# Moving the release of gathered edge groups from the vector engine to the tensor engine, across the heavy, block-end, mixing and light rounds

A Trainium2 kernel in raw Bass, reviewed for correctness before it was run.

## The reference

~~~python
import numpy as np
import jax
import jax.numpy as jnp
def _softmax(x, axis=-1):
    return jax.nn.softmax(x, axis=axis)
def _gelu(x):
    return jax.nn.gelu(x, approximate=True)
def _silu(x):
    return jax.nn.silu(x)
def _sigmoid(x):
    return jax.nn.sigmoid(x)
def _layernorm(x, axis=-1, eps=1e-05):
    m = jnp.mean(x, axis=axis, keepdims=True)
    v = jnp.var(x, axis=axis, keepdims=True)
    return (x - m) / jnp.sqrt(v + eps)
def _scatter_add(tgt, idx, src, axis=0):
    return tgt.at[idx].add(src)
def _segment_sum(src, seg, n):
    return jax.ops.segment_sum(src, seg, n)
kernel_name = 'mk_gps_d1_gnn_r8_d618f6'
def setup_inputs(seed: int=0):
    np.random.seed(seed)
    _w = jnp.asarray
    def _rec_inputs():
        import jax
        import jax.numpy as jnp
        _gk = jax.random.key(seed)
        x = -0.0003713 + 1 * jax.random.normal(jax.random.fold_in(_gk, 1), (6250, 256), jnp.float32)
        src = jax.random.randint(jax.random.fold_in(_gk, 2), (200000,), 0, 6250, jnp.int32)
        dst = jnp.minimum((6250 * jax.random.uniform(jax.random.fold_in(_gk, 3), (200000,)) ** 2.0).astype(jnp.int32), 49999)
        _o = jnp.argsort(dst, stable=True)
        src = src[_o]
        dst = dst[_o]
        edge_weight = jax.random.uniform(jax.random.fold_in(_gk, 12), (200000,), jnp.float32, 0.0, 0.999999)
        return (x, src, dst, edge_weight)
    x, src, dst, edge_weight = _rec_inputs()
    def _L0_gnn_setup():
        import jax, jax.numpy as jnp
        import numpy as np
        N_NODES = 6250
        N_EDGES = 100000
        D_IN = 256
        D_OUT = 256
        key = jax.random.key(seed)
        ks = jax.random.split(key, 7)
        stdv = 1.0 / np.sqrt(D_OUT)
        x = jax.random.normal(ks[0], (N_NODES, D_IN), dtype=jnp.float32)
        edge_src = jax.random.randint(ks[1], (N_EDGES,), 0, N_NODES, dtype=jnp.int32)
        edge_dst = jax.random.randint(ks[2], (N_EDGES,), 0, N_NODES, dtype=jnp.int32)
        edge_weight = jax.random.uniform(ks[3], (N_EDGES,), dtype=jnp.float32)
        W_self = jax.random.uniform(ks[4], (D_IN, D_OUT), minval=-stdv, maxval=stdv, dtype=jnp.float32)
        W_neighbor = jax.random.uniform(ks[5], (D_IN, D_OUT), minval=-stdv, maxval=stdv, dtype=jnp.float32)
        bias = jax.random.uniform(ks[6], (D_OUT,), minval=-stdv, maxval=stdv, dtype=jnp.float32)
        return {'x': x, 'edge_src': edge_src, 'edge_dst': edge_dst, 'edge_weight': edge_weight, 'W_self': W_self, 'W_neighbor': W_neighbor, 'bias': bias}
    _L0_gnn_all = _L0_gnn_setup()
    _L0_gnn_in = {k: v for k, v in _L0_gnn_all.items() if k in ('W_self', 'W_neighbor', 'bias')}
    del _L0_gnn_all
    def _L0_mix_setup():
        import jax, jax.numpy as jnp
        import numpy as np
        HEADS, DIM_HEAD = (8, 64)
        EPS = 1e-05
        def instance_norm(t):
            mu = jnp.mean(t, axis=-1, keepdims=True)
            var = jnp.mean((t - mu) ** 2, axis=-1, keepdims=True)
            return (t - mu) * jax.lax.rsqrt(var + EPS)
        key = jax.random.key(seed)
        k1, k2, k3, k4 = jax.random.split(key, 4)
        B, N, D = (8, 1024, 256)
        inner = HEADS * DIM_HEAD
        x = jax.random.normal(k1, (B, N, D), jnp.float32)
        w_qkv = jax.random.normal(k2, (3 * inner, D), jnp.float32) / np.sqrt(D).astype(np.float32)
        w_out = jax.random.normal(k3, (D, inner), jnp.float32) / np.sqrt(inner).astype(np.float32)
        b_out = 0.01 * jax.random.normal(k4, (D,), jnp.float32)
        return {'x': x, 'w_qkv': w_qkv, 'w_out': w_out, 'b_out': b_out}
    _L0_mix_all = _L0_mix_setup()
    _L0_mix_in = {k: v for k, v in _L0_mix_all.items() if k in ('w_qkv', 'w_out', 'b_out')}
    del _L0_mix_all
    def _L0_ffn_setup():
        import jax, jax.numpy as jnp
        import numpy as np
        B, S, D, H, E, K = (8, 1024, 256, 1024, 8, 2)
        key = jax.random.key(seed)
        ks = jax.random.split(key, 7)
        s_in = 1.0 / np.sqrt(D)
        s_hid = 1.0 / np.sqrt(H)
        return {'x': jax.random.normal(ks[0], (B, S, D), dtype=jnp.float32), 'Wg': jax.random.uniform(ks[1], (E, D), jnp.float32, -s_in, s_in), 'bg': jax.random.uniform(ks[2], (E,), jnp.float32, -s_in, s_in), 'W1': jax.random.uniform(ks[3], (E, H, D), jnp.float32, -s_in, s_in), 'b1': jax.random.uniform(ks[4], (E, H), jnp.float32, -s_in, s_in), 'W2': jax.random.uniform(ks[5], (E, D, H), jnp.float32, -s_hid, s_hid), 'b2': jax.random.uniform(ks[6], (E, D), jnp.float32, -s_hid, s_hid)}
    _L0_ffn_all = _L0_ffn_setup()
    _L0_ffn_in = {k: v for k, v in _L0_ffn_all.items() if k in ('Wg', 'bg', 'W1', 'b1', 'W2', 'b2')}
    del _L0_ffn_all
    return {'x': x, 'src': src, 'dst': dst, 'edge_weight': edge_weight, 'L0_gnn_W_self': _L0_gnn_in['W_self'], 'L0_gnn_W_neighbor': _L0_gnn_in['W_neighbor'], 'L0_gnn_bias': _L0_gnn_in['bias'], 'L0_mix_w_qkv': _L0_mix_in['w_qkv'], 'L0_mix_w_out': _L0_mix_in['w_out'], 'L0_mix_b_out': _L0_mix_in['b_out'], 'L0_ffn_Wg': _L0_ffn_in['Wg'], 'L0_ffn_bg': _L0_ffn_in['bg'], 'L0_ffn_W1': _L0_ffn_in['W1'], 'L0_ffn_b1': _L0_ffn_in['b1'], 'L0_ffn_W2': _L0_ffn_in['W2'], 'L0_ffn_b2': _L0_ffn_in['b2']}
def reference(x, src, dst, edge_weight, L0_gnn_W_self, L0_gnn_W_neighbor, L0_gnn_bias, L0_mix_w_qkv, L0_mix_w_out, L0_mix_b_out, L0_ffn_Wg, L0_ffn_bg, L0_ffn_W1, L0_ffn_b1, L0_ffn_W2, L0_ffn_b2):
    import jax
    import jax.numpy as jnp
    def _L0_gnn_ref(x, edge_src, edge_dst, edge_weight, W_self, W_neighbor, bias):
        import jax, jax.numpy as jnp
        import numpy as np
        N_NODES = 6250
        N_EDGES = 100000
        D_IN = 256
        D_OUT = 256
        act_self = x @ W_self
        support = x @ W_neighbor
        gathered = support[edge_src] * edge_weight[:, None]
        act_neighbor = jax.ops.segment_sum(gathered, edge_dst, num_segments=N_NODES)
        return act_self + act_neighbor + bias
    def _L0_mix_ref(x, w_qkv, w_out, b_out):
        import jax, jax.numpy as jnp
        import numpy as np
        HEADS, DIM_HEAD = (8, 64)
        EPS = 1e-05
        def instance_norm(t):
            mu = jnp.mean(t, axis=-1, keepdims=True)
            var = jnp.mean((t - mu) ** 2, axis=-1, keepdims=True)
            return (t - mu) * jax.lax.rsqrt(var + EPS)
        B, N, _ = x.shape
        H, Dh = (HEADS, DIM_HEAD)
        qkv = jnp.einsum('bnd,ed->bne', x, w_qkv)
        q, k, v = jnp.split(qkv, 3, axis=-1)
        def to_heads(t):
            return t.reshape(B, N, H, Dh).transpose(0, 2, 1, 3)
        q, k, v = (to_heads(q), to_heads(k), to_heads(v))
        k = instance_norm(k)
        v = instance_norm(v)
        dots = jnp.einsum('bhnd,bhne->bhde', k, v)
        out = jnp.einsum('bhnd,bhde->bhne', q, dots) / N
        out = out.transpose(0, 2, 1, 3).reshape(B, N, H * Dh)
        return jnp.einsum('bne,de->bnd', out, w_out) + b_out
    def _L0_ffn_ref(x, Wg, bg, W1, b1, W2, b2):
        import jax, jax.numpy as jnp
        import numpy as np
        B, S, D, H, E, K = (8, 1024, 256, 1024, 8, 2)
        gate_scores = jnp.einsum('bsd,ed->bse', x, Wg) + bg
        topk_scores, topk_idx = jax.lax.top_k(gate_scores, K)
        topk_probs = jax.nn.softmax(topk_scores, axis=-1)
        combine = jnp.sum(topk_probs[..., None] * jax.nn.one_hot(topk_idx, E, dtype=x.dtype), axis=-2)
        out = jnp.zeros_like(x)
        for e in range(E):
            h = jax.nn.relu(jnp.einsum('bsd,hd->bsh', x, W1[e]) + b1[e])
            y = jnp.einsum('bsh,dh->bsd', h, W2[e]) + b2[e]
            out = out + combine[..., e:e + 1] * y
        return out
    xn = _layernorm(x, axis=-1)
    x = x + _L0_gnn_ref(xn, src, dst, edge_weight, L0_gnn_W_self, L0_gnn_W_neighbor, L0_gnn_bias) + _L0_mix_ref(xn[None], L0_mix_w_qkv, L0_mix_w_out, L0_mix_b_out)[0]
    x = x + _L0_ffn_ref(_layernorm(x, axis=-1)[None], L0_ffn_Wg, L0_ffn_bg, L0_ffn_W1, L0_ffn_b1, L0_ffn_W2, L0_ffn_b2)[0]
    return x
_drawn_inputs = setup_inputs
def setup_inputs(seed=0):
    import zlib
    import numpy as np
    out = dict(_drawn_inputs(seed))
    spreads = {}
    factors = {'L0_gnn_bias': 3.005,
     'L0_mix_b_out': 8.0,
     'L0_ffn_bg': 3.778,
     'L0_ffn_b1': 8.0,
     'L0_ffn_b2': 8.0}
    for name, (base, spread) in spreads.items():
        noise = np.random.default_rng([zlib.crc32(name.encode()), seed]).standard_normal(out[name].shape)
        drawn = base * np.exp(spread * noise) if base else spread * noise
        out[name] = jnp.asarray(drawn.astype(out[name].dtype))
    for name, factor in factors.items():
        out[name] = (out[name] * factor).astype(out[name].dtype)
    return out
~~~

## The kernel before

This version passed the check below.

Parts that the change does not touch are left out, as marked.

~~~python
import numpy as np
import concourse.bass as bass
from concourse import mybir
from contextlib import ExitStack
F32 = mybir.dt.float32
I32 = mybir.dt.int32
I16 = mybir.dt.int16
BF16 = mybir.dt.bfloat16
ALU = mybir.AluOpType
ACT = mybir.ActivationFunctionType
AX = mybir.AxisListType
P = 128
NODES = 6250
TILES = -(-NODES // P)
ROWS = TILES * P
D = 256
KD = D // P
EDGES = 200000
GT = 8
RING = 4
GROUPS = RING * -(-EDGES // (P * GT * RING))
ECOLS = GROUPS * GT
ROUNDS = GROUPS // RING
HEAVY = 5
WIDE = 4
WINDOWS = HEAVY * P // WIDE
PER_BLOCK = P // WIDE
PER_TURN = 4
TURNS = PER_BLOCK // PER_TURN
STAGES = ((0, 1, ((0, 8, (4,)),), 2), (1, 2, ((0, 4, (4,)), (4, 8, (2, 2))), 2), (2, HEAVY - 1, ((0, 8, (2, 2)),), 2),
          (HEAVY - 1, HEAVY, ((0, 8, (2, 2)),), 1))
KV_STAGES = ((0, HEAVY - 1, 2), (HEAVY - 1, HEAVY, 1))
ROUNDS_MIX = 2
assert all(sum(gs) == RING for _, _, parts, _ in STAGES for _, _, gs in parts)
ROUNDS_HEAVY = sum((b1 - b0) * (sum((j1 - j0) // len(gs) for j0, j1, gs in parts) + 1) for b0, b1, parts, _ in STAGES)
KV_BLOCK = TURNS + 2
RCOLS = TILES * WIDE
UNROLL = 3
SETS = 2
assert RING % SETS == 0
CHUNKP = 98
CHUNKJ = ECOLS // CHUNKP
assert CHUNKP * CHUNKJ == ECOLS
LIGHT_LEAST = ROUNDS_HEAVY + ROUNDS_MIX + 1
MIXED = -(-TILES // (ROUNDS_MIX * RING - 2))
STREAM = 7
BIASED = -(-TILES // HEAVY)
PART = 7
PARTS = TILES // PART
LAG = PART + 2
RING3 = 8
MASK = 2 ** 20 - 1
assert TILES % STREAM == 0 and STREAM == PART and HEAVY * KV_BLOCK == TILES + 1 and BIASED * HEAVY <= TILES + 1
QUAD = 1024
assert WIDE == 4 and QUAD >= TILES * WIDE and QUAD * WINDOWS < 2 ** 24
assert ROUNDS % 2 == 1
HEADS, DH = 8, 64
INNER = HEADS * DH
PAIRS = INNER // P
E, H = 8, 1024
HJ = H // P
TOPK = 2
SLOT_TILES = 2 * -(-((ROWS * TOPK + E * (P - 1)) // P) // 2)
LEAST_TILES = ROWS * TOPK // P
EXPERT = KD * H + HJ * D
KEPT = E * EXPERT - (2 * PAIRS * D + 2 * KD * D + PAIRS * P + PAIRS * D)
FREE_EXPERTS = KEPT // EXPERT
EPS = 1e-5
DEEP = 4
INV = 7
AHEAD = 2
INVS = TOPK * TILES // INV
# ... lines 73 to 126 left out
def graph_layer(nc, x, src, dst, dst_fwd, dst_rev, ew, w_self, w_nb, gnn_bias, w_q, w_kv, w_o, b_out, w_g, b_g, w_1, b_1, w_2, b_2, out):
    ctx = ExitStack()
    with ctx:
        def sb(name, shape, dt=F32):
            return ctx.enter_context(nc.sbuf_tensor(name, shape, dt))
        def ps(name, cols):
            return ctx.enter_context(nc.psum_tensor(name, [P, cols], F32))
        def sem(name):
            return ctx.enter_context(nc.semaphore(name))
        support_d = nc.dram_tensor("support_d", (ROWS, D), F32).ap()
        xnT_d = nc.dram_tensor("xnT_d", (TILES, P, D), F32).ap()
        xn2_d = nc.dram_tensor("xn2_d", (ROWS, D), F32).ap()
# ... lines 139 to 159 left out
        R_ = sb("R_", [P, PER_TURN * UNROLL * RCOLS])
# ... lines 161 to 185 left out
        S = early.take(SETS * GT, P)
        L = early.take(PER_TURN * UNROLL, P)
# ... lines 188 to 201 left out
        G = early.take(RING, GT, D)
        at_A = early.at
        A = early.take(TILES, P)
# ... lines 205 to 241 left out
        R = R_[:, :].rearrange("p (r n) -> p r n", n=RCOLS)
# ... lines 243 to 247 left out
        GH = GROUPS // 2
        psA = [ps(f"psA{i}", 512) for i in range(2)]
        psBB = ctx.enter_context(nc.psum_tensor("psBB", [P, 2, 512], F32))
# ... lines 251 to 256 left out
        def wait_apart(eng, *waits):
            for w, v in waits:
                wait(eng, w, v)
            if any(not isinstance(v, int) for _, v in waits):
                eng.sem_inc(passed, 1)
        def within(v, low, high):
            return nc.s_assert_within(v, low, high, skip_runtime_bounds_check_because="it follows from the tables")
        def loaded(eng, words, *bounds):
# ... lines 265 to 281 left out
        def ends_of(eng, g, n):
            words = counts_of(eng, "first", loaded(eng, gtab[0:1, bass.ds(g * 3, n + 1, 3)]), 1, GROUPS * TILES + 1)
            return [(words[j], words[j + 1]) for j in range(n)]
        def rounds_of(eng, body, end):
            first = 0
            for b0, b1, parts, tiles in STAGES:
# ... lines 288 to 297 left out
                first += (b1 - b0) * per_block
        def windows_of(eng, W, n=PER_TURN, q0=0):
            words = loaded(eng, wtab[0:1, bass.ds(W * 2, 2 * n + 2 * PER_TURN - 1)])
            turns = WINDOWS * ECOLS
# ... lines 302 to 331 left out
        with nc.Block() as block:
# ... lines 333 to 348 left out
            def _(pool):
# ... lines 350 to 366 left out
                nc.gpsimd.iota(index.bitcast(I32), pattern=[[1, RCOLS]], base=0, channel_multiplier=0).then_inc(k_more, 1)
                nc.gpsimd.memset(zeros[:, :], 0.0).then_inc(k_more, 1)
                nc.gpsimd.memset(ones_b[:, :], 1.0).then_inc(k_more, 1)
                nc.gpsimd.memset(acc[:, TILES, :], 0.0).then_inc(k_more, 1)
# ... lines 371 to 418 left out
            def _(dve):
                step = Steps(dve, v1)
                dve.wait_ge(k_done, 9)
                def stats(c):
# ... lines 423 to 427 left out
                    dve.sem_inc(stats1, 1)
                def norms(first, end):
                    for t in range(first, end):
                        if t % PART == 0:
# ... lines 432 to 546 left out
            def _(pe):
# ... lines 548 to 556 left out
                def product(t):
# ... lines 558 to 562 left out
                    last.then_inc(sup_mm, 1)
                def turns(first, end):
                    for t in range(first, end):
                        turn(t)
# ... lines 567 to 581 left out
                pe.wait_ge(lo_ready, 1)
                nc.tensor.matmul(psC[1][:, 0:GROUPS], ones[0:1, :], grow[0:1, 0, :], start=True, stop=True).then_inc(low_row, 1)
                turns(25, 35)
                pe.wait_ge(reach, 1)
# ... lines 586 to 606 left out
        counts, counts_row, tables = (sem(n) for n in ("counts", "counts_row", "tables"))
        abs_ready, cur_ready = ([sem(f"{n}{q}") for q in range(PER_TURN)] for n in ("abs_ready", "cur_ready"))
        next_lanes = sem("next_lanes")
        l_ready, r_ready, lr_used = ([sem(f"{n}{q}") for q in range(PER_TURN)] for n in ("l_ready", "r_ready", "lr_used"))
        evicted, applied, apply_added = (sem(n) for n in ("evicted", "applied", "apply_added"))
        summed = [sem(f"summed{s}") for s in range(2)]
# ... lines 613 to 616 left out
        part = [p[:, 0:2 * RCOLS].rearrange("p (i c) -> p i c", i=2) for p in (psD, psE)]
        mark = [p[:, 2 * RCOLS:2 * RCOLS + 1] for p in (psD, psE)]
        A_quarters = A.rearrange("p h (i l) -> p i h l", i=PER_TURN)
        def odd(v):
            return v - (v >> 1) * 2
        whole = psC[1][:, 0:D]
        quarters = [range(0, 13), range(13, 25), range(25, 37), range(37, TILES)]
        masked, dwo_mm, dwo_ready, m_mm, m_ready = (sem(n) for n in (
            "masked", "dwo_mm", "dwo_ready", "m_mm", "m_ready"))
        v3, v3b = sem("v3"), sem("v3b")
        x1_mm, x1_add = sem("x1_mm"), sem("x1_add")
        mixed = [psC[0], psC[1], psA[0], psA[1], psD, psE]
        late_steps = 0
        with nc.Block() as block:
# ... lines 631 to 667 left out
            def _(pool):
                r0 = pool.value_load(r0tab[0:1, 0:1], min_val=0, max_val=ROUNDS - LIGHT_LEAST)
                HALF = RING * GT // 2
                def take_sources(r, h):
                    nc.gpsimd.tensor_copy(idxs[:, h * HALF:(h + 1) * HALF],
                                          srcs[:, bass.ds(r * (RING * GT) + h * HALF, HALF)]).then_inc(idx_ready, 1)
                def gather_round(i, later):
                    for s in range(RING):
                        if s == 1:
                            if later:
                                wait_apart(pool, (gathered[2], i * (16 * GT)), (gathered[3], i * (16 * GT)))
                            take_sources(within(pool.snap(r0 + i), 0, ROUNDS - 1), 1)
                        if s == 3:
                            wait_apart(pool, (gathered[0], i * (16 * GT) + 16 * GT), (gathered[1], i * (16 * GT) + 16 * GT))
                            take_sources(within(pool.snap(r0 + i + 1), 0, ROUNDS), 0)
                        wait_apart(pool,
                                   (idx_ready, i * 2 + s // 2 + 1),
                                   (group_used, i * RING + s + 1))
                        for t in range(GT):
                            nc.gpsimd.indirect_dma_start(
# ... lines 688 to 690 left out
                take_sources(r0, 0)
                gather_round(0, False)
                rounds = within(pool.snap(pool.snap(ROUNDS - r0) & MASK), LIGHT_LEAST, ROUNDS)
                with pool.Fori(1, rounds) as i:
                    gather_round(i, True)
            @block.scalar
            def _(act):
                act.wait_ge(tables, 1)
                chunks = act.alloc_register("chunks")
                def select_source(q, pb, f, end):
                    act.reg_mov(chunks, f - pb * UNROLL)
                    with act.Fori(pb, end) as turn:
                        c = within(act.snap(chunks) + turn * UNROLL, 0, ECOLS)
                        act.wait_ge(l_ready[q], act.snap(turn * 2))
                        for t in range(UNROLL - 1):
                            nc.scalar.activation(apart[q][:, t, :], iota[:, :], ACT.Abs, bias=nlo[:, bass.ds(c + t, 1)],
                                                 scale=1.0).then_inc(abs_ready[q], 1)
                        for t in range(UNROLL - 1):
                            act.wait_ge(lr_used[q], act.snap(turn * UNROLL + t))
                            act.wait_ge(abs_ready[q], act.snap(turn * 2 + t))
                            nc.scalar.activation(L[:, q * UNROLL + t, :], apart[q][:, t, :], ACT.Relu,
                                                 bias=ones[:, 0:1], scale=-1.0).then_inc(l_ready[q], 1)
                def evict(b, p, turn, place):
                    wait_apart(act,
                               (summed[p], turn + 1),
                               (applied, b + 1))
                    at = within(act.snap(place * WIDE), 0, TURNS * WIDE - WIDE)
                    nc.scalar.activation(A_quarters[:, 2 * p:2 * p + 2, :, bass.ds(at, WIDE)],
                                         part[p].rearrange("p i (h d) -> p i h d", d=WIDE),
# ... lines 720 to 730 left out
                def turn_of(b, j, more):
                    W = b * PER_BLOCK + j * PER_TURN
                    kt = b * KV_BLOCK + j
                    four = windows_of(act, W + 2, PER_TURN if more else 2, 2)
                    square(kt)
                    select_source(*four[0])
# ... lines 737 to 743 left out
                for b0, b1, tiles in KV_STAGES:
                    with act.Fori(b0, b1) as b:
                        for window in windows_of(act, b * PER_BLOCK, 2):
                            select_source(*window)
                        with act.Fori(0, TURNS - 1) as j:
                            turn_of(b, j, True)
                        turn_of(b, TURNS - 1, False)
                        for u in range(tiles):
                            square(b * KV_BLOCK + TURNS + u)
                            root(b * KV_BLOCK + TURNS + u)
            @block.vector
            def _(dve):
                step = Steps(dve, v2)
                for free in (ps_free, kvn_ready, apply_added):
                    dve.sem_inc(free, 1)
                dve.sem_inc(pair_used, SETS)
                for q in range(PER_TURN):
                    dve.sem_inc(abs_ready[q], 1)
                    dve.sem_inc(l_ready[q], 2)
# ... lines 763 to 780 left out
                step(nc.vector.memset(S[:, 0:PAIRS, :], 0.0))
                step(nc.vector.memset(psBB[:, :, 0:D], 0.0))
                dve.sem_inc(v2k, 1)
                r0 = dve.value_load(r0tab[0:1, 0:1], min_val=0, max_val=ROUNDS - LIGHT_LEAST)
# ... lines 785 to 796 left out
                by_word = wtab[0:1, :].rearrange("p (w c) -> p w c", c=2)
                for q in range(PER_TURN):
                    mine = turns[:, q::PER_TURN]
                    step(nc.vector.tensor_tensor_scan(scan[:, q::PER_TURN], zero[:, q::PER_TURN], mine, 1.0, ALU.add, ALU.add))
                step(nc.vector.memset(wtab[0:1, 0:2 * PER_TURN], 1))
                step(nc.vector.tensor_copy(by_word[:, PER_TURN:, 0], scan))
                step(nc.vector.memset(by_word[:, WINDOWS:, 1], 0))
                step(nc.vector.tensor_copy(by_word[:, 0:WINDOWS, 1], f))
# ... lines 805 to 810 left out
                    dve.reg_mov(register, value)
                def add_sum(n):
                    dve.wait_ge(ps_free, n)
                    b = within(dve.snap(block_due), 0, TILES - 1)
                    q = bass.ds(within(dve.snap(lane_due), 0, P - 1), 1)
                    total = psBB[:, within(odd(n), 0, 1), 0:D]
                    nc.vector.scalar_tensor_tensor(out=acc[:, b, :], in0=total, scalar=since[:, q], in1=acc[:, b, :],
                                                   op0=ALU.mult, op1=ALU.add)
                    nc.vector.scalar_tensor_tensor(out=acc[:, b + 1, :], in0=total, scalar=before[:, q], in1=acc[:, b + 1, :],
                                                   op0=ALU.mult, op1=ALU.add).then_inc(ps_free, 1)
                    dve.reg_mov(block_due, dve.snap(block_before))
                    dve.reg_mov(lane_due, dve.snap(lane_before))
                def groups_from(r):
                    g = within(dve.snap(r0 * RING + r * RING), 0, GROUPS - RING)
                    groups = groups_of(dve, g, RING)
                    dve.wait_ge(ps_free, groups[0][0])
                    nc.vector.tensor_copy(cols, dst_wts[:, :, bass.ds(g * GT, RING * GT)]).then_inc(cols_ready, 1)
                    wait_apart(dve, (cols_ready, r + 1))
                    return [(s, *group) for s, group in enumerate(groups)]
                def select_node(s, first, block, lane, end):
                    mine = cols[:, 0, s * GT:(s + 1) * GT]
                    dve.wait_ge(pair_used, first)
                    dve.sem_inc(group_used, 1)
                    with dve.Fori(first, end) as n:
                        dve.reg_alu(again, n - first, 1, ALU.min)
                        dve.reg_alu(pair_due, dve.snap(again) + n, 0, ALU.max)
                        dve.wait_ge(pair_used, dve.snap(pair_due))
                        add_sum(n)
                        dve.reg_mov(block_before, within(n - first + block, 0, TILES - 1))
                        dve.reg_mov(lane_before, lane)
                        for t in range(GT):
                            c = s * GT + t
                            nc.vector.tensor_scalar(S[:, s % SETS * GT + t, :], index[:, 0:P],
                                                    cols[:, 0, c:c + 1], cols[:, 1, c:c + 1],
                                                    ALU.is_equal, ALU.mult).then_inc(s_ready[t], 1)
                        dve.wait_ge(s_ready[GT - 1], n)
                        nc.vector.tensor_scalar(mine, mine, -float(P), None, ALU.add).then_inc(next_lanes, 1)
                        dve.wait_ge(next_lanes, n)
                def select_place(W, q, pb, f, end):
                    s = q % 2
                    dve.reg_mov(chunks, f - pb * UNROLL)
                    dve.reg_mov(window, W * 2 + 2 * q)
                    with dve.Fori(pb, end) as turn:
                        c = within(dve.snap(chunks) + turn * UNROLL, 0, ECOLS)
                        moved = shift[:, bass.ds(within(dve.snap(window), 0, 2 * WINDOWS - 2), 3)]
                        dve.wait_ge(r_ready[q], dve.snap(turn * UNROLL))
                        nc.vector.tensor_tensor(cur[:, q, :, :], edges[:, :, bass.ds(c, UNROLL)],
                                                moved.unsqueeze(2).to_broadcast([P, 3, UNROLL]), ALU.subtract).then_inc(cur_ready[q], 1)
                        dve.wait_ge(cur_ready[q], turn)
                        for t in range(UNROLL):
                            dve.wait_ge(lr_used[q], dve.snap(turn * UNROLL + t))
                            if t == UNROLL - 1:
                                nc.vector.tensor_scalar(L[:, q * UNROLL + t, :], iota[:, :], cur[:, q, 2, t:t + 1], 0.0,
# ... lines 864 to 866 left out
                def head_sums(kt):
                    dve.wait_ge(kv_sq, kt * 2 + 2)
                    nc.vector.tensor_reduce(kvs[:, 0, :], per_head(sq), AX.X, ALU.add).then_inc(v2k, 1)
                def add_bias(b, end):
                    mine = acc[:, bass.ds(b * BIASED, BIASED), :]
                    dve.wait_ge(ps_free, end)
                    nc.vector.tensor_tensor(mine, mine, bias[:, :].unsqueeze(1).to_broadcast([P, BIASED, D]),
                                            ALU.add).then_inc(biased, 1)
# ... lines 875 to 886 left out
                def body(b, turns, r):
                    groups = iter(groups_from(r))
                    for g, j in turns:
                        kt = b * KV_BLOCK + j
                        W = b * PER_BLOCK + j * PER_TURN
                        select_node(*next(groups))
                        four = windows_of(dve, W)
                        for q in range(PER_TURN):
                            if q and q % (PER_TURN // g) == 0:
                                select_node(*next(groups))
                            if q == 2:
# ... lines 898 to 916 left out
                def keep_dots():
                    dve.wait_ge(dots_mm, TILES + 1)
                    late(nc.vector.tensor_copy(flat(dots), psC[0][:, :]))
                    late(nc.vector.memset(dots[0:DH, :, DH:P], 0.0))
                    late(nc.vector.memset(dots[DH:P, :, 0:DH], 0.0))
# ... lines 922 to 927 left out
                def keep_m():
# ... lines 929 to 933 left out
                    dve.sem_inc(m_ready, 1)
                def add_mixed(first, end):
                    dve.wait_ge(ps_free, end)
                    for t in range(first, min(first + MIXED, TILES)):
                        dve.wait_ge(x1_mm, t + 1)
                        nc.vector.tensor_tensor(acc[:, t, :], acc[:, t, :], mixed[t % len(mixed)][:, 0:D],
                                                ALU.add).then_inc(x1_add, 1)
                    dve.wait_ge(x1_add, min(first + MIXED, TILES))
                    dve.sem_inc(passed, 1)
                at = 0
                for r in range(ROUNDS_MIX):
                    for s, *group in groups_from(ROUNDS_HEAVY + r):
                        select_node(s, *group)
                        if at == 0:
                            keep_dots()
                        elif at == 1:
                            keep_dwo()
                        elif at == 2:
                            keep_m()
                            add_mixed(0, group[3])
                        else:
                            add_mixed((at - 2) * MIXED, group[3])
                        at += 1
                nonlocal late_steps
                late_steps = late.n
                rounds = within(dve.snap(dve.snap(ROUNDS - r0) & MASK), LIGHT_LEAST, ROUNDS)
                with dve.Fori(ROUNDS_HEAVY + ROUNDS_MIX, rounds) as r:
                    for group in groups_from(r):
                        select_node(*group)
                pairs = dve.value_load(gtab[0:1, 3 * GROUPS:3 * GROUPS + 1], min_val=1, max_val=GROUPS * TILES + 1)
                for n in (pairs, pairs + 1):
                    wait_apart(dve, (pair_used, n))
                    add_sum(n)
                wait_apart(dve, (ps_free, pairs + 2))
                dve.wait_ge(v2, step.n)
            @block.tensor
            def _(pe):
                pe.sem_inc(kv_mm, 1)
                pe.sem_inc(applied, 1)
                pe.sem_inc(sup_used, STREAM)
                pe.sem_inc(evicted, 2)
                pe.sem_inc(group_used, RING - SETS)
                r0 = pe.value_load(r0tab[0:1, 0:1], min_val=0, max_val=ROUNDS - LIGHT_LEAST)
                pe.wait_ge(counts, 1)
                for out_, v in ((psD, below), (psE, above)):
                    for j in range(CHUNKJ):
                        last = nc.tensor.matmul(out_[0:1, 0:WINDOWS], ones_b[0:CHUNKP, 0:1], v[0:CHUNKP, j, :],
                                                start=(j == 0), stop=(j == CHUNKJ - 1))
                last.then_inc(counts_row, 1)
                pe.wait_ge(kv_w, 1)
                blank = S[:, 0:PAIRS, :].rearrange("p t q -> p (t q)")
                nc.tensor.matmul(psC[0][:, :], ident[:, :], blank, start=True, stop=False).then_inc(dots_mm, 1)
                def groups_from(r):
                    g = within(pe.snap(r0 * RING + r * RING), 0, GROUPS - RING)
                    full = pe.snap(r * (16 * GT) + 16 * GT)
                    return [(s, full, *group) for s, group in enumerate(ends_of(pe, g, RING))]
                def sum_group(s, full, first, end):
                    with pe.Fori(first, end) as n:
                        pe.wait_ge(ps_free, pe.snap(n + 1))
                        bank = within(odd(n), 0, 1)
                        pe.wait_ge(gathered[s], full)
                        for t in range(GT):
                            pe.wait_ge(s_ready[t], n)
                            last = nc.tensor.matmul(psBB[:, bank, 0:D], S[:, s % SETS * GT + t, :],
                                                    G[:, s, t, :], start=(t == 0), stop=(t == GT - 1))
                        last.then_inc(pair_used, 1)
                def open_pair(p, pair):
                    pe.wait_ge(evicted, pe.snap(pair + 1))
                    nc.tensor.matmul(mark[p], zeros[:, :], zeros[:, 0:1], start=True, stop=False)
                def sum_window(q, pb, f, end):
                    with pe.Fori(pb, end) as turn:
                        for t in range(UNROLL):
                            if t < UNROLL - 1:
                                pe.wait_ge(l_ready[q], pe.snap(turn * 2 + t + 1))
                            pe.wait_ge(r_ready[q], pe.snap(turn * UNROLL + t + 1))
                            nc.tensor.matmul(part[q // 2][:, q % 2, :], L[:, q * UNROLL + t, :], R[:, q * UNROLL + t, :],
                                             start=False, stop=False).then_inc(lr_used[q], 1)
                def close_pair(p):
                    nc.tensor.matmul(mark[p], zeros[:, :], zeros[:, 0:1], start=False, stop=True).then_inc(summed[p], 1)
                def keys_values(kt):
                    wait_apart(pe,
                               (xk_in, kt * 16 + 16),
                               (kvn_ready, kt * 2 + 1))
                    for c in range(2):
                        for k in range(KD):
                            last = nc.tensor.matmul(psA[c][:, :], xk[:, k, :], wkv[:, k, c * INNER:(c + 1) * INNER],
                                                    start=(k == 0), stop=(k == KD - 1))
                    last.then_inc(kv_mm, 1)
                def add_dots(kt, stop=False):
                    pe.wait_ge(kvn_ready, kt * 2 + 3)
                    for h in range(PAIRS):
                        cols = slice(h * P, (h + 1) * P)
                        last = nc.tensor.matmul(psC[0][:, cols], kvn[:, INNER + h * P:INNER + (h + 1) * P],
                                                kvn[:, cols], start=False, stop=stop and h == PAIRS - 1)
                    last.then_inc(dots_mm, 1)
                def apply(b, hi):
                    pe.wait_ge(sup_in[hi % STREAM], b * (16 * (TILES // STREAM)) + 16 * (hi // STREAM) + 16)
                    nc.tensor.matmul(whole, A[:, hi, :], sup_s[hi % STREAM],
                                     start=(hi == 0), stop=(hi == TILES - 1)).then_inc(sup_used, 1)
                def body(b, turns, r):
                    groups = None
                    for g, j in turns:
                        W = b * PER_BLOCK + j * PER_TURN
                        kt = b * KV_BLOCK + j
                        keys_values(kt)
                        groups = groups or iter(groups_from(r))
                        four = windows_of(pe, W)
                        for q in range(PER_TURN):
                            if q % (PER_TURN // g) == 0:
                                sum_group(*next(groups))
                            if q % 2 == 0:
                                open_pair(q // 2, b * (PER_BLOCK // 2) + j * (PER_TURN // 2) + q // 2)
                            sum_window(*four[q])
                            if q % 2:
                                close_pair(q // 2)
                        add_dots(kt)
                def end_block(b, r, tiles):
                    keys_values(tiles[0])
                    groups = groups_from(r)
                    sum_group(*groups[0])
                    wait_apart(pe,
                               (evicted, b * (PER_BLOCK // 2) + PER_BLOCK // 2 + 2),
                               (apply_added, b + 1))
                    for hi in quarters[0]:
                        apply(b, hi)
                    sum_group(*groups[1])
                    add_dots(tiles[0], len(tiles) == 1)
                    for hi in quarters[1]:
                        apply(b, hi)
                    for kt in tiles[1:]:
                        keys_values(kt)
                    sum_group(*groups[2])
                    for hi in quarters[2]:
                        apply(b, hi)
                    sum_group(*groups[3])
                    for hi in quarters[3]:
                        apply(b, hi)
                    pe.wait_ge(sup_used, b * TILES + TILES + STREAM)
                    pe.sem_inc(applied, 1)
                    for kt in tiles[1:]:
                        add_dots(kt)
                rounds_of(pe, body, end_block)
                def dots_out():
                    pe.wait_ge(m_in, 48)
                    pe.wait_ge(masked, 1)
                    for h in range(PAIRS):
                        last = nc.tensor.matmul(psA[h // 2][:, (h % 2) * D:(h % 2 + 1) * D], dots[:, h, :], wo[:, h, :],
                                                start=True, stop=True)
                    last.then_inc(dwo_mm, 1)
                def query_dots_out():
                    pe.wait_ge(dwo_ready, 1)
                    for c, out_ in enumerate((psD, psE)):
                        for h in range(PAIRS):
                            last = nc.tensor.matmul(out_[:, 0:D], wq[:, h, c * P:(c + 1) * P], dwo[:, h, :],
                                                    start=(h == 0), stop=(h == PAIRS - 1))
                    last.then_inc(m_mm, 1)
                def mix(t):
                    i = t % PART
                    pe.wait_ge(m_ready, 1)
                    pe.wait_ge(xl_in[i], xl_past + t // PART * 16 + 16)
                    wait(pe, x1_add, t - len(mixed) + 1)
                    for k in range(KD):
                        last = nc.tensor.matmul(mixed[t % len(mixed)][:, 0:D], xl[:, i, k, :], mtot[:, k, :],
                                                start=(k == 0), stop=(k == KD - 1))
                    last.then_inc(x1_mm, 1)
                at = 0
                for r in range(ROUNDS_MIX):
                    for group in groups_from(ROUNDS_HEAVY + r):
                        sum_group(*group)
                        if at == 0:
                            dots_out()
                        elif at == 1:
                            query_dots_out()
                        else:
                            for t in range((at - 2) * MIXED, min((at - 1) * MIXED, TILES)):
                                mix(t)
                        at += 1
                rounds = within(pe.snap(pe.snap(ROUNDS - r0) & MASK), LIGHT_LEAST, ROUNDS)
                with pe.Fori(ROUNDS_HEAVY + ROUNDS_MIX, rounds) as r:
                    for group in groups_from(r):
                        sum_group(*group)
        stats3, std3, x1_out = sem("stats3"), sem("std3"), sem("x1_out")
        xn3_ready, turned, xT3_ready, gate_mm = (sem(n) for n in ("xn3_ready", "turned", "xT3_ready", "gate_mm"))
        gap, gap_exp, chosen, counted = (sem(n) for n in ("gap", "gap_exp", "chosen", "counted"))
        xn2_out = xT_out + sup_out
        stored = [16 * (TILES // DEEP + (s % DEEP == 0)) for s in range(RING3)]
        xn3 = [xn[:, s, :] for s in range(DEEP)] + [R_[:, s * D:(s + 1) * D] for s in range(RING3 - DEEP)]
        ew_in, b2_in, tok_ready, dummy_ready = sem("ew_in"), sem("b2_in"), sem("tok_ready"), sem("dummy_ready")
        places, inv_ready, inv_ph, inv_mm = (sem(n) for n in ("places", "inv_ready", "inv_ph", "inv_mm"))
        inv_L_ready = sem("inv_L_ready")
        route = Arena(accs)
        TE = (TILES, E)
        lg, eq, cand, one1, one2, lg2, both_, ta, tb, exc, slot = (route.take(*TE) for _ in range(11))
        m1, m2, i1, gapv, gexp, den = (route.take(TILES) for _ in range(6))
        te, tc, td, base = (route.take(E) for _ in range(4))
        te_i = route.take(E, dtype=I32)
        trow = route.take(2, SLOT_TILES)
        nt_i = route.take(4, dtype=I32)
        posf = route.take(TILES)
        inv = Arena(accs)
        inv_L = inv.take(2, INV * P)
        inv_R = inv.take(2, INV * 2 * SLOT_TILES)
        inv_H = inv.take(2, INV * SLOT_TILES)
        inv.at = max(inv.at, route.at)
        prob, tok1 = inv.take(TOPK, TILES), inv.take(TOPK, TILES)
        hi, lo = inv.take(TOPK, TILES), inv.take(TOPK, TILES)
        pos_i, hl_i = inv.take(TOPK, TILES, dtype=I32), inv.take(TOPK, TILES, dtype=I32)
        spare = inv.take(2, SLOT_TILES)
# ... lines 1142 to 1144 left out
        with nc.Block() as block:
# ... lines 1146 to 1212 left out
            def _(dve):
# ... lines 1214 to 1266 left out
                dve.wait_ge(counted, 1)
                step(nc.vector.tensor_copy(flat(ta), psC[1][:, 0:TILES * E]))
                a, b = ta, tb
                for d in doublings(TILES):
                    step(nc.vector.tensor_copy(b[:, 0:d, :], a[:, 0:d, :]))
                    step(nc.vector.tensor_tensor(b[:, d:, :], a[:, d:, :], a[:, 0:TILES - d, :], ALU.add))
                    a, b = b, a
                step(nc.vector.tensor_tensor(flat(exc), flat(a), psC[1][:, 0:TILES * E], ALU.subtract))
                step(nc.vector.tensor_scalar(te, a[:, TILES - 1, :], float(P - 1), None, ALU.add))
                step(nc.vector.tensor_copy(te_i, te))
# ... lines 1277 to 1285 left out
                step(nc.vector.tensor_scalar(base, base, float(P), None, ALU.mult))
                step(nc.vector.tensor_tensor(flat(slot), flat(exc), psC[0][:, 0:TILES * E], ALU.add))
                step(nc.vector.tensor_tensor(slot, slot, by_expert(base), ALU.add))
                for k, one in enumerate((one1, one2)):
# ... lines 1290 to 1292 left out
                step(nc.vector.tensor_scalar(flat(hl_i), flat(pos_i), 7, None, ALU.arith_shift_right))
                step(nc.vector.tensor_copy(flat(hi), flat(hl_i)))
                step(nc.vector.tensor_scalar(flat(hl_i), flat(pos_i), P - 1, None, ALU.bitwise_and))
                step(nc.vector.tensor_copy(flat(lo), flat(hl_i)))
# ... lines 1297 to 1307 left out
                for i in range(INVS):
# ... lines 1309 to 1313 left out
                    nc.vector.tensor_tensor(h, iota[:, 0:SLOT_TILES].unsqueeze(1).to_broadcast([P, INV, SLOT_TILES]),
                                            flat(hi)[:, q].unsqueeze(2).to_broadcast([P, INV, SLOT_TILES]),
                                            ALU.is_equal).then_inc(inv_ready, 1)
                    nc.vector.tensor_tensor(inv_L[:, i % 2, :].rearrange("p (q n) -> p q n", q=INV),
# ... lines 1318 to 1335 left out
            def _(pe):
# ... lines 1337 to 1355 left out
                nc.tensor.matmul(psC[0][:, 0:TILES * E], before[:, :], flat(both_), start=True, stop=True)
                nc.tensor.matmul(psC[1][:, 0:TILES * E], ones[:, :], flat(both_), start=True, stop=True).then_inc(counted, 1)
                for i in range(INVS):
                    pe.wait_ge(inv_L_ready, i + 1)
# ... lines 1360 to 1393 left out
        with nc.Block() as block:
# ... lines 1395 to 1483 left out
            def _(pe):
                pe.sem_inc(g1_done, 2)
                pe.sem_inc(g2_done, 2)
                def turn_x(t, s, uses):
# ... lines 1488 to 1491 left out
                    last.then_inc(xs_read, 1)
                def first(c):
                    pe.wait_ge(w1s_ready, c.t + 1)
                    pe.wait_ge(xsT_ready, c.t + 3)
# ... lines 1496 to 1521 left out
def kernel(**a):
# ... lines 1523 to 1553 left out
    args = [nc.dram_tensor(n, v.shape, mybir.dt.from_np(v.dtype), kind="ExternalInput").ap() for n, v in arrays.items()]
    out = nc.dram_tensor("out", (ROWS + P, D), F32, kind="ExternalOutput").ap()
# ... lines 1556 to 1559 left out
~~~

## The change

The ring of gathered rows `G` has four slots, and until now the vector engine released a slot when it came to select a later group, so the gathers ran only part of the ring ahead. This version lets the tensor engine release a slot itself: after a group's sums it issues a one-column matmul of zeros whose completion raises `group_used`. All `RING` slots are granted at the start, and the vector engine loses one wait and one increment per group. The zero matmul goes to a spare column of a bank that the tensor engine holds at that moment: the `mark` column, column `D` of `psC[1]`, or column `D` of the free `psBB` bank.

~~~diff
--- before.py
+++ after.py
@@ -828,10 +828,8 @@
                     wait_apart(dve, (cols_ready, r + 1))
                     return [(s, *group) for s, group in enumerate(groups)]
                 def select_node(s, first, block, lane, end):
                     mine = cols[:, 0, s * GT:(s + 1) * GT]
-                    dve.wait_ge(pair_used, first)
-                    dve.sem_inc(group_used, 1)
                     with dve.Fori(first, end) as n:
                         dve.reg_alu(again, n - first, 1, ALU.min)
                         dve.reg_alu(pair_due, dve.snap(again) + n, 0, ALU.max)
                         dve.wait_ge(pair_used, dve.snap(pair_due))
@@ -971,9 +969,9 @@
                 pe.sem_inc(kv_mm, 1)
                 pe.sem_inc(applied, 1)
                 pe.sem_inc(sup_used, STREAM)
                 pe.sem_inc(evicted, 2)
-                pe.sem_inc(group_used, RING - SETS)
+                pe.sem_inc(group_used, RING)
                 r0 = pe.value_load(r0tab[0:1, 0:1], min_val=0, max_val=ROUNDS - LIGHT_LEAST)
                 pe.wait_ge(counts, 1)
                 for out_, v in ((psD, below), (psE, above)):
                     for j in range(CHUNKJ):
@@ -996,8 +994,14 @@
                             pe.wait_ge(s_ready[t], n)
                             last = nc.tensor.matmul(psBB[:, bank, 0:D], S[:, s % SETS * GT + t, :],
                                                     G[:, s, t, :], start=(t == 0), stop=(t == GT - 1))
                         last.then_inc(pair_used, 1)
+                def free_group(column):
+                    nc.tensor.matmul(column, zeros[:, :], zeros[:, 0:1], start=False, stop=False).then_inc(group_used, 1)
+                def free_light_group(end):
+                    pe.wait_ge(ps_free, pe.snap(end + 1))
+                    nc.tensor.matmul(psBB[:, within(odd(end), 0, 1), D:D + 1], zeros[:, :], zeros[:, 0:1],
+                                     start=True, stop=True).then_inc(group_used, 1)
                 def open_pair(p, pair):
                     pe.wait_ge(evicted, pe.snap(pair + 1))
                     nc.tensor.matmul(mark[p], zeros[:, :], zeros[:, 0:1], start=True, stop=False)
                 def sum_window(q, pb, f, end):
@@ -1038,12 +1042,15 @@
                         keys_values(kt)
                         groups = groups or iter(groups_from(r))
                         four = windows_of(pe, W)
                         for q in range(PER_TURN):
-                            if q % (PER_TURN // g) == 0:
+                            summed_now = q % (PER_TURN // g) == 0
+                            if summed_now:
                                 sum_group(*next(groups))
                             if q % 2 == 0:
                                 open_pair(q // 2, b * (PER_BLOCK // 2) + j * (PER_TURN // 2) + q // 2)
+                            if summed_now:
+                                free_group(mark[q // 2])
                             sum_window(*four[q])
                             if q % 2:
                                 close_pair(q // 2)
                         add_dots(kt)
@@ -1055,18 +1062,23 @@
                                (evicted, b * (PER_BLOCK // 2) + PER_BLOCK // 2 + 2),
                                (apply_added, b + 1))
                     for hi in quarters[0]:
                         apply(b, hi)
+                        if hi == 0:
+                            free_group(psC[1][:, D:D + 1])
                     sum_group(*groups[1])
+                    free_group(psC[1][:, D:D + 1])
                     add_dots(tiles[0], len(tiles) == 1)
                     for hi in quarters[1]:
                         apply(b, hi)
                     for kt in tiles[1:]:
                         keys_values(kt)
                     sum_group(*groups[2])
+                    free_group(psC[1][:, D:D + 1])
                     for hi in quarters[2]:
                         apply(b, hi)
                     sum_group(*groups[3])
+                    free_group(psC[1][:, D:D + 1])
                     for hi in quarters[3]:
                         apply(b, hi)
                     pe.wait_ge(sup_used, b * TILES + TILES + STREAM)
                     pe.sem_inc(applied, 1)
@@ -1099,8 +1111,9 @@
                 at = 0
                 for r in range(ROUNDS_MIX):
                     for group in groups_from(ROUNDS_HEAVY + r):
                         sum_group(*group)
+                        free_light_group(group[3])
                         if at == 0:
                             dots_out()
                         elif at == 1:
                             query_dots_out()
@@ -1111,8 +1124,9 @@
                 rounds = within(pe.snap(pe.snap(ROUNDS - r0) & MASK), LIGHT_LEAST, ROUNDS)
                 with pe.Fori(ROUNDS_HEAVY + ROUNDS_MIX, rounds) as r:
                     for group in groups_from(r):
                         sum_group(*group)
+                        free_light_group(group[3])
         stats3, std3, x1_out = sem("stats3"), sem("std3"), sem("x1_out")
         xn3_ready, turned, xT3_ready, gate_mm = (sem(n) for n in ("xn3_ready", "turned", "xT3_ready", "gate_mm"))
         gap, gap_exp, chosen, counted = (sem(n) for n in ("gap", "gap_exp", "chosen", "counted"))
         xn2_out = xT_out + sup_out
~~~

## The check

The check is the build for the chip, then a run in the instruction-level simulator with its race detector on. The run must end, and the outputs must be finite and agree with the reference within bounds. The ways it can end:

A. it passes
B. a data race: two accesses to the same memory (SBUF, PSUM or DRAM) that nothing orders, a PSUM bank conflict among them
C. a semaphore race: a wait that different increments can meet, or an increment or clear that is not ordered with a wait and can change what the wait sees
D. deadlock or hang: instructions wait on each other for ever, whether the build finds the cycle, the simulator stops, or the run times out
E. NaN or inf turns up in an output or on the way
F. wrong values: finite, but they differ from the reference by more than the check allows
G. a read of memory that was never written or still holds another tile's data, or an access out of bounds
H. the build refuses the kernel: no space, an operand or instruction that the hardware rules do not allow, or a check of the builder such as low-precision accumulation
I. the chip stops the program with an error

## The review, before the run

**Ring accounting.** The gather of group k waits for `group_used` >= k + 1. Before, the count was 2 + (j + 1) at `select_node` of group j, where `pair_used >= first` proved group j-2 finished. Now it is 4 + (j + 1) after group j's zero matmul, which admits gather j+4 into group j's slot. Matmuls complete in program order, as the Trainium skill's TensorE page states, so that completion covers all reads of `G[:, s]`. Every `sum_group` has exactly one release, in the body, in `end_block` (four) and in both light loops. Safe.

**Removed vector wait.** On the first trip `again` is 0, so `pair_due` is `first` and the loop makes the same wait. `S` stays protected.

**Heavy turns.** `free_group(mark[q // 2])` always falls between `open_pair`, which waits on `evicted`, and `close_pair`. ScalarE reads that bank only after `summed`. It adds zeros with `start=False`, so no written-bits are cleared. Safe for g = 4 and g = 2.

**Block end.** The first release follows `apply(b, 0)`, whose `start=True` cleared the bits of `psC[1]`. The last one precedes `quarters[3]`. Column `D` is therefore overwritten with zero, then has zero added, and lies outside `whole`. Safe.

**`psBB` bank of a light release.** `add_sum(end)` drains bank `odd(end)`, and `ps_free` >= end + 1 proves it finished. The vector engine's next read is of the other bank. No bank conflict, and `start=True` harms nothing there.

**The wait in `free_light_group`.** `ps_free` starts at 1 and each `add_sum(n)` raises it to n + 1. After `select_node` has handled pairs first..end-1 it is exactly `end`. The wait for `end + 1` therefore needs `add_sum(end)`, which runs only in the first trip of the vector engine's *next* `select_node`. So the tensor engine may not pass until the vector engine has left everything between those two calls.

In the plain light loop nothing stands between them except `groups_from`, which needs nothing new from the tensor engine. After the last group, the tail's `add_sum(pairs)` supplies the count. The mixing rounds differ:

- at = 0: the vector engine runs `keep_dots`, which waits on `dots_mm` from earlier, then enters group 1. The tensor engine passes.
- at = 1: `keep_dwo` depends on `dots_out`, issued at tensor at = 0. The vector engine then enters group 2 and the tensor engine passes to `query_dots_out`.
- at = 2: the vector engine runs `select_node`, `keep_m`, then `add_mixed(0, group[3])`. That passes `dve.wait_ge(ps_free, end)` and stops at `dve.wait_ge(x1_mm, t + 1)` with t = 0. The tensor engine has summed group 2 and stands in `pe.wait_ge(ps_free, pe.snap(end + 1))`, ahead of `mix(0)`. Only `mix` raises `x1_mm`.

With `ps_free` = end, the tensor engine needs `add_sum(end)` from group 3's `select_node`. The vector engine needs `x1_mm` = 1 from `mix(0)`. MIXED is 9, so nine such counts are needed before it can move on. Neither side can move, for any data. The old code went straight from `sum_group` to `mix`, since the last pair needs only `ps_free` >= end.

**Earlier failures.** Granting four slots at once lets gathers into `G[:, 2:4]` start before the vector engine's table setup ends. If setup scratch in the hidden part of the arena lay over those two slots, a race would come first. Nothing shown says so. Shapes and dtypes of the zero matmuls match those of `open_pair`.

Least trusted: `free_light_group(group[3])` in the `ROUNDS_MIX` loop, before `mix`.

A 3%, B 4%, C 2%, D 86%, E 1%, F 1%, G 1%, H 2%, I 0%

Forecast: D

## The result

The version deadlocked.

~~~text
DeadlockException: Deadlock detected!
simulate(): machine quiescent with 14 timeline(s) still parked — deadlock:
  core 0 I-10239: parked on SemWait { wait: SyncWait { sync_type: semaphore, id: 218, ant_name: Some("x1_mm"), wait_mode: sem_ge_imm, wait_value: Some(1), wait_reg: None }, receive_overhead_ns: 7 }
  core 0 I-10241: parked on DeviceAcquire { device: Engine { engine: DVE, component: WAIT_STAGE }, role: OTHER, parts: DeviceParts { mask: 65535, mode: 0 } }
  core 0 I-10243: parked on DeviceAcquire { device: Engine { engine: DVE, component: WAIT_STAGE }, role: OTHER, parts: DeviceParts { mask: 65535, mode: 0 } }
  core 0 I-10245: parked on DeviceAcquire { device: Engine { engine: DVE, component: WAIT_STAGE }, role: OTHER, parts: DeviceParts { mask: 65535, mode: 0 } }
  core 0 I-10247: parked on DeviceAcquire { device: Engine { engine: DVE, component: WAIT_STAGE }, role: OTHER, parts: DeviceParts { mask: 65535, mode: 0 } }
  core 0 I-10249: parked on DeviceAcquire { device: Engine { engine: DVE, component: WAIT_STAGE }, role: OTHER, parts: DeviceParts { mask: 65535, mode: 0 } }
  core 0 I-10251: parked on DeviceAcquire { device: Engine { engine: DVE, component: WAIT_STAGE }, role: OTHER, parts: DeviceParts { mask: 65535, mode: 0 } }
  core 0 I-10253: parked on DeviceAcquire { device: Engine { engine: DVE, component: WAIT_STAGE }, role: OTHER, parts: DeviceParts { mask: 65535, mode: 0 } }
  core 0 I-10255: parked on DeviceAcquire { device: Engine { engine: DVE, component: WAIT_STAGE }, role: OTHER, parts: DeviceParts { mask: 65535, mode: 0 } }
  core 0 I-16718: parked on SemWait { wait: SyncWait { sync_type: semaphore, id: 97, ant_name: Some("barrier_Pool_Activation_PE_DVE_SP_release"), wait_mode: sem_ge_imm, wait_value: Some(1), wait_reg: None }, receive_overhead_ns: 4 }
  core 0 I-20708: parked on SemWait { wait: SyncWait { sync_type: semaphore, id: 157, ant_name: Some("ps_free"), wait_mode: sem_ge_reg, wait_value: None, wait_reg: Some("PE_tmp_15843") }, receive_overhead_ns: 12 }
  core 0 I-2268: parked on SemWait { wait: SyncWait { sync_type: semaphore, id: 218, ant_name: Some("x1_mm"), wait_mode: sem_ge_imm, wait_value: Some(1), wait_reg: None }, receive_overhead_ns: 0 }
  core 0 I-2591: parked on SemWait { wait: SyncWait { sync_type: semaphore, id: 153, ant_name: Some("group_used"), wait_mode: sem_ge_reg, wait_value: None, wait_reg: Some("Pool_tmp_2588") }, receive_overhead_ns: 8 }
  Core 0: DVE waits for PE, PE waits for DVE.
  The program has branches, so an instruction said to be still to come may never run.
[cut]
~~~

## The repair

A later version passed the same check. Against the failing version:

~~~diff
--- before.py
+++ after.py
@@ -1092,40 +1092,43 @@
                         last = nc.tensor.matmul(psA[h // 2][:, (h % 2) * D:(h % 2 + 1) * D], dots[:, h, :], wo[:, h, :],
                                                 start=True, stop=True)
                     last.then_inc(dwo_mm, 1)
                 def query_dots_out():
                     pe.wait_ge(dwo_ready, 1)
                     for c, out_ in enumerate((psD, psE)):
                         for h in range(PAIRS):
                             last = nc.tensor.matmul(out_[:, 0:D], wq[:, h, c * P:(c + 1) * P], dwo[:, h, :],
                                                     start=(h == 0), stop=(h == PAIRS - 1))
+                            if h == 0:
+                                free_group(out_[:, D:D + 1])
                     last.then_inc(m_mm, 1)
-                def mix(t):
+                def mix(t, frees):
                     i = t % PART
                     pe.wait_ge(m_ready, 1)
                     pe.wait_ge(xl_in[i], xl_past + t // PART * 16 + 16)
                     wait(pe, x1_add, t - len(mixed) + 1)
                     for k in range(KD):
                         last = nc.tensor.matmul(mixed[t % len(mixed)][:, 0:D], xl[:, i, k, :], mtot[:, k, :],
                                                 start=(k == 0), stop=(k == KD - 1))
+                        if frees and k == 0:
+                            free_group(mixed[t % len(mixed)][:, D:D + 1])
                     last.then_inc(x1_mm, 1)
                 at = 0
                 for r in range(ROUNDS_MIX):
                     for group in groups_from(ROUNDS_HEAVY + r):
                         sum_group(*group)
-                        free_light_group(group[3])
                         if at == 0:
                             dots_out()
                         elif at == 1:
                             query_dots_out()
                         else:
                             for t in range((at - 2) * MIXED, min((at - 1) * MIXED, TILES)):
-                                mix(t)
+                                mix(t, t == (at - 2) * MIXED)
                         at += 1
                 rounds = within(pe.snap(pe.snap(ROUNDS - r0) & MASK), LIGHT_LEAST, ROUNDS)
                 with pe.Fori(ROUNDS_HEAVY + ROUNDS_MIX, rounds) as r:
                     for group in groups_from(r):
                         sum_group(*group)
                         free_light_group(group[3])
         stats3, std3, x1_out = sem("stats3"), sem("std3"), sem("x1_out")
         xn3_ready, turned, xT3_ready, gate_mm = (sem(n) for n in ("xn3_ready", "turned", "xT3_ready", "gate_mm"))
         gap, gap_exp, chosen, counted = (sem(n) for n in ("gap", "gap_exp", "chosen", "counted"))
~~~

## Which parts matter

Each of these was run through the same check:

- only the part of the repair at lines 1115 to 1115 (from `free_light_group(group[3])`) of the failing version: deadlocked, as before
- the repair without its part at lines 1110 to 1110 (from `last.then_inc(x1_mm, 1)`) of the failing version: deadlocked, as before
- the repair without its part at lines 1115 to 1115 (from `free_light_group(group[3])`) of the failing version: failed with a data race ("RaceCondition: Single-core race (core 0) / WRITE(big) without proper synchronization with prior op READ(big) which is PE instruction #2956, but this WRITE is only synchronized with PE instructions through #2947. The current op is SDMA packets on SWDGE queue 0 (qPoolDynamic) engines 0,1,2,3,4,5,6,7,8,9,10,11,12,13,14,15 (#1051 on engine 0). / Prior Instruction I-15828 :  PE Matmult out=[dt.float32@psBB_set:R[PE_tmp_15826][[1024, 128], [1, 256]]] in=[dt.float32@big_set+21617:[[32768, 128], [1, 256]], dt.float32@big_set+7901:[[32768, 128], [1, 128]]] start_")

## Why

**The lines.** The cycle is closed by `free_light_group(group[3])` in the `ROUNDS_MIX` loop of the tensor engine. It stands between `sum_group(*group)` and the `mix(t)` loop. Its body begins with `pe.wait_ge(ps_free, pe.snap(end + 1))`.

**What that wait needs.** `ps_free` starts at 1, and each `add_sum(n)` raises it to n + 1. When `select_node` has handled the pairs first to end - 1, `ps_free` is `end`. Only `add_sum(end)` gives `end + 1`, and it runs in the first trip of the vector engine's next `select_node`.

**Code order at `at == 2`.**
- Vector engine: `select_node` of this group, `keep_m()`, `add_mixed(0, group[3])`, and only then `select_node` of the next group.
- Tensor engine: `sum_group` of this group, `free_light_group`, and only then `mix(0)`.

In `add_mixed` the vector engine passes `dve.wait_ge(ps_free, end)` and stops at `dve.wait_ge(x1_mm, t + 1)` with t = 0. Only `mix` raises `x1_mm`. The tensor engine stops before `mix(0)`, wanting a count that lies behind the vector engine's stop.

**The message.** The vector engine is parked on `x1_mm` with `wait_value: Some(1)`, which is t = 0. The tensor engine is parked on `ps_free` with a register value, and the tool adds "DVE waits for PE, PE waits for DVE." The register's value is not printed. However, the last `sum_group` wait of the group needs only `end`, which the vector engine has already seen, so the larger wait of `free_light_group` is the one left. The Pool wait on `group_used` is a consequence, since releases have stopped.

The groups `at == 0` and `at == 1` get through. What the vector engine does between those calls needs nothing that lies behind the blocked wait.

**The repair.** It deletes the call at line 1115, which removes the `ps_free` edge. The releases move into columns `D:D + 1` of banks that the tensor engine already holds there. Two come in `query_dots_out`, one for each of `psD` and `psE`. One comes in the first `mix` of each later group: t = 0, 9, 18, 27, 36, 45. That is eight releases for eight groups. Each still follows its group's sums in the tensor engine's order, and none waits on `ps_free`, so this cures the cycle.

**The runs of parts.**
- Deleting line 1115 alone still deadlocked. By count, the eight releases are then missing, so the gather for `at == 4` never gets its slot and `sum_group` waits on `gathered`.
- Leaving out the release in `mix` also deadlocked. Six are missing, and the gathers stop at `at == 6`.
- Keeping line 1115 beside the new releases gave a data race on `big`: a gather writes what a matmul into `psBB` read. By count, groups are then released twice, so a gather can be let into a slot whose sums nothing orders before it.

The deletion and the release in `mix` are therefore both needed. No run isolates the release in `query_dots_out`. By count, leaving it out would let the gathers run two slots less far ahead rather than stop them (not run).

**Not involved.** The removed wait and increment in `select_node`, the start value `RING`, the releases in heavy turns and block ends, and `free_light_group` in the last light loop all stand unchanged in the version that passed.

**Not settled.** The two deadlocked part runs show no log, so their stopping points above come from arithmetic. Parts of `keep_dwo` and `keep_m` are left out.

## On a chip

Yes: the two waits need each other whatever the timing, so the kernel would hang on a chip. This rests on the code's order of waits and on the Trainium skill's page on debugging hangs, which names unsatisfiable semaphore waits as a cause and says that an execute that outlives its time limit comes back as `NRT_TIMEOUT` or status 1204.

## The review in hindsight

The forecast was right, and so was the mechanism. The deciding step was to ask where the count comes from: "The wait for `end + 1` therefore needs `add_sum(end)`, which runs only in the first trip of the vector engine's *next* `select_node`." The review then walked what the vector engine does between two `select_node` calls, group by group. At `at == 2` it met `add_mixed`, whose wait on `x1_mm` at t = 0 is the one the tool printed.

It also separated the mixing loop from the last light loop, where the same call is harmless; the passing version keeps the call there. Its side worry, that four slots granted at once might race with setup scratch, did not come true: the version that passed also starts from `pe.sem_inc(group_used, RING)`.

## What to carry to other kernels

When a release moves to another engine and gains a wait of its own, find the exact increment that meets the wait and list everything the raising engine must finish before it. If anything in that list needs work the waiting engine issues after the wait, the two stop each other. Check every call site: here the same helper hung in one loop and ran in another. Count releases per group as well, since in the runs above too few gave a deadlock and too many gave a data race on the ring.
